# A change to a kernel

A Trainium2 kernel in raw Bass. Each change is traced through the code before it is run; then its result is given, and at the end why.

## The inputs

The reference program's inputs, by name, type and shape:

~~~text
L0_attn_hidden_states: float32 [4, 1024, 256]
L0_attn_in_proj_w: float32 [256, 1024]
L0_attn_conv_w: float32 [512, 4]
L0_attn_conv_b: float32 [512]
L0_attn_x_proj_w: float32 [512, 96]
L0_attn_dt_proj_w: float32 [64, 512]
L0_attn_dt_bias: float32 [512]
L0_attn_A_log: float32 [512, 16]
L0_attn_D_param: float32 [512]
L0_attn_out_proj_w: float32 [512, 256]
L0_ffn_gate_w: float32 [8, 256]
L0_ffn_gate_b: float32 [8]
L0_ffn_w1: float32 [8, 256, 512]
L0_ffn_b1: float32 [8, 512]
L0_ffn_w2: float32 [8, 512, 256]
L0_ffn_b2: float32 [8, 256]
L1_attn_Wqa: float32 [256, 64]
L1_attn_Wqb: float32 [64, 256]
L1_attn_Wkva: float32 [256, 32]
L1_attn_Wkvb: float32 [32, 128]
L1_attn_Wout: float32 [256, 256]
L1_attn_bout: float32 [256]
L1_ffn_gate_w: float32 [256, 8]
L1_ffn_w1: float32 [8, 256, 1024]
L1_ffn_w2: float32 [8, 1024, 256]
~~~

## The kernel

This version passes the check below. Parts that the changes do not touch are left out, as marked.

~~~python
from contextlib import ExitStack
import numpy as np
import concourse.bass as bass
from concourse import mybir
F32 = mybir.dt.float32
BF16 = mybir.dt.bfloat16
I32 = mybir.dt.int32
ALU = mybir.AluOpType
ACT = mybir.ActivationFunctionType
AX = mybir.AxisListType.X
P = 128
BANK = 512
BATCH, SEQ, DM = 4, 1024, 256
TOK = BATCH * SEQ
NT = TOK // P
TPB = SEQ // P
KC = DM // P
LN_EPS = 1e-5
DI, NST, NTAP, RANK = 512, 16, 4, 64
MT = DI // P
NBC = 2 * NST
XD = RANK + NBC
# ... lines 23 to 30 stand in the diff
    def __init__(self, n, name, pairs):
        self.loaded, self.pairs = n.sem(f"{name}_loaded"), pairs
        self.total = 16 * len(pairs)
    def start(self, sp):
        for dst, src in self.pairs:
# ... lines 36 to 42 left out
def layernorm_transpose(nc, stage, g, xnT, xn_all, load_from=None, rows_to=None, zero=(), ahead=()):
    with ExitStack() as ctx:
        n = Names(nc, ctx, stage)
# ... lines 46 to 53 left out
        if zero:
            zeros = n.sb("zeros", [P, max(rows.shape[-1] for rows in zero)])
        X, PS, ident = g["X"], g["PS"], g["ident"]
        block = ctx.enter_context(nc.Block())
# ... lines 58 to 60 left out
        def _(sp):
# ... lines 62 to 64 left out
            if load_from is not None:
                rows = load_from.rearrange("b (t p) c -> p (b t) c", p=P)
                for i in range(4):
                    sp.dma_start(X[:, i * QT:(i + 1) * QT, :], rows[:, i * QT:(i + 1) * QT, :]).then_inc(x_in[i], 16)
            for loads in ahead:
                loads.start(sp)
            for rows in zero:
                sp.wait_ge(zero_made, 1)
                sp.dma_start(rows, zeros[:, 0:rows.shape[-1]]).then_inc(zero_out, 16)
# ... lines 74 to 87 left out
        def turned(pair):
            return xnT[:, :, bass.ds(pair * 2 * P, 2 * P)].rearrange("p k (t x) -> p k t x", t=2)
# ... lines 90 to 92 left out
        def _(dve):
            def chain(half):
                at = slice(half * HT, (half + 1) * HT)
# ... lines 96 to 104 left out
                dve.tensor_scalar(var[:, at], var[:, at], 1.0 / DM, LN_EPS, ALU.mult, ALU.add).then_inc(small, 1)
# ... lines 106 to 113 left out
            for half in range(2):
                for i in (2 * half, 2 * half + 1):
                    if load_from is not None:
# ... lines 117 to 131 left out
        def _(act):
            for half in range(2):
                at = slice(half * HT, (half + 1) * HT)
# ... lines 135 to 161 left out
CH = 512
NCH = TOK // CH
HB = SEQ // CH
# ... lines 165 to 178 left out
def mamba_front(nc, g, xnT, bc_parts, dram, weights, ahead):
    with ExitStack() as ctx:
        n = Names(nc, ctx, "front")
        PS = g["PS"]
        w_in, w_x, w_dt, taps, cbias, loads = weights
        XS = 4
        xpad = n.sb("xpad", [P, MT, NTAP - 1 + SEQ])
# ... lines 186 to 207 left out
        block = ctx.enter_context(nc.Block())
        NIN, CBANK, DTBANK = 3, 3, 4
        def head(q):
            return q < NCH
        def mid(q):
            return 0 <= q - 1 < NCH
        def tail(q):
            return 0 <= q - 2 < NCH
        STEPS = range(NCH + 2)
        PLACES = []
        for q in range(NCH + 1):
# ... lines 219 to 224 left out
        def _(sp):
            ahead.start(sp)
# ... lines 227 to 245 left out
            for s in range(XS):
                sp.wait_ge(out_x[s], 16 * (NCH // XS))
            for s in range(2):
                sp.wait_ge(out_z[s], 16 * (NCH // 2))
                sp.wait_ge(out_bc[s], 16 * (NCH // 2))
            sp.wait_ge(out_dt, 16 * NCH)
            sp.wait_ge(out_du, 16 * NCH)
        @block.tensor
        def _(pe):
# ... lines 255 to 266 left out
            def in_proj(kind, q, m):
                bank_free(kind, q, m)
                col = m if kind == "x" else MT + m
                for k in range(KC):
                    mm = pe.matmul(PS[:, bank_of(kind, q, m), :], w_in[:, k, col * P:(col + 1) * P],
                                   xnT[:, k, q * CH:(q + 1) * CH], start=k == 0, stop=k == KC - 1)
# ... lines 273 to 369 left out
        def _(dve):
# ... lines 371 to 409 left out
            def split_bc(c):
                at = slice(c * CH, (c + 1) * CH)
# ... lines 412 to 431 left out
        def _(pool):
            for c in range(NCH):
# ... lines 434 to 443 left out
def scan_weights(n, g):
# ... lines 445 to 447 left out
    w_out = n.sb("w_out", [P, MT, DM])
    loads = Loads(n, "scan", [(a_neg[:, :, :], g["a_log"].rearrange("(m p) s -> p m s", p=P)),
                              (d_par[:, :], g["d_par"].rearrange("(m p) -> p m", p=P)),
                              (w_out[:, :, :], g["w_out"].rearrange("(m p) c -> p m c", p=P)),
                              (rows_of[:, :], g["c_rows_of"])])
    return rows_of, a_neg, d_par, w_out, loads
def mamba_scan(nc, g, bc_parts, dram, weights):
    with ExitStack() as ctx:
        n = Names(nc, ctx, "scan")
        PS, X, ident = g["PS"], g["X"], g["ident"]
        rows_of, a_neg, d_par, w_out, loads = weights
# ... lines 459 to 463 left out
        dt, du = n.sb("dt", [P, 2, SEQ]), n.sb("du", [P, 2, SEQ])
        xc, zs = n.sb("xc", [P, SEQ]), n.sb("zs", [P, SEQ])
        c_all = n.sb("c_all", [P, NST, SEQ])
        b_all = n.sb("b_all", [P, NP, SEQ])
        dA, h = (n.sb(x, [P, 2, SEQ]) for x in ("dA", "h"))
        dBu = n.sb("dBu", [P, SEQ])
        hC = n.sb("hC", [P, NHC, SEQ])
        yz = n.sb("yz", [P, MT, SEQ])
# ... lines 472 to 481 left out
        block = ctx.enter_context(nc.Block())
        YB, OB = 4, 6
        LAG = 3
        HALVES = SEQ // BANK
# ... lines 486 to 508 left out
        def _(sp):
            def rows(r, b):
                return dram["bc"][r:r + 1, bass.ds(b * SEQ, SEQ)].to_broadcast([P, SEQ])
            def load_c(b, s):
                sp.dma_start(c_all[:, s, :], rows(NST + s, b)).then_inc(c_in[s], 16)
            def load_b(b, i):
                sp.dma_start(b_all[:, i, :], rows(POOL_S[i], b)).then_inc(b_in[i], 16)
# ... lines 516 to 547 left out
        def _(pe):
# ... lines 549 to 567 left out
            def out_proj(b, i, half):
# ... lines 569 to 574 left out
                for m in range(half * MT // 2, (half + 1) * MT // 2):
                    mm = pe.matmul(PS[:, OB + i % 2, 0:DM], yz[:, m, i * P:(i + 1) * P], w_out[:, m, :],
# ... lines 577 to 615 left out
        def _(dve):
# ... lines 617 to 652 left out
            def add_out(b, i):
                k = b * TPB + i
                dve.wait_ge(out_psum, k + 1)
                dve.tensor_tensor(X[:, k, :], X[:, k, :], PS[:, OB + i % 2, 0:DM], ALU.add).then_inc(out_added, 1)
            def group(b, m, first, last, out):
                before = (b, m - 1) if m else (b - 1, MT - 1)
                for s in range(NST):
# ... lines 660 to 662 left out
                    step = out_step(m, s, out)
                    if step and step[1]:
                        add_out(b - 1, step[0])
# ... lines 666 to 712 left out
def expert_probs(nc, stage, g, xnT, weights, probs):
    with ExitStack() as ctx:
        n = Names(nc, ctx, stage)
        PS, ident = g["PS"], g["ident"]
        w, bias_sb, loads = weights
# ... lines 718 to 720 left out
        ROUNDS = NCH // CG
        lt_psum, lt_copied, tok_psum, step, exps = (n.sem(x) for x in ("lt_psum", "lt_copied", "tok_psum", "step", "exps"))
        block = ctx.enter_context(nc.Block())
        TC = CH // P
        @block.tensor
        def _(pe):
            loads.wait(pe)
            for r in range(ROUNDS):
                for k in range(KC):
                    for j in range(CG):
                        mm = pe.matmul(PS[j * GW:(j + 1) * GW, r, :], w[:, k, :],
                                       xnT[:, k, (r * CG + j) * CH:(r * CG + j + 1) * CH],
# ... lines 733 to 741 left out
        def _(act):
# ... lines 743 to 745 left out
            act.wait_ge(step, ROUNDS + 2)
            act.activation(probs[:, :, :], probs[:, :, :], ACT.Exp).then_inc(exps, 1)
        @block.vector
        def _(dve):
            loads.wait(dve)
            for r in range(ROUNDS):
# ... lines 752 to 754 left out
                if not biased:
                    dve.tensor_copy(dst, src).then_inc(step, 1)
                else:
                    dve.tensor_tensor(dst, src, bias_sb[:, None, None, :].to_broadcast([P, CG, TC, NE]),
                                      ALU.add).then_inc(step, 1)
            dve.wait_ge(step, ROUNDS)
            dve.tensor_reduce(top[:, :], probs[:, :, :], AX, ALU.max).then_inc(step, 1)
            dve.wait_ge(step, ROUNDS + 1)
            dve.tensor_tensor(probs[:, :, :], probs[:, :, :], top[:, :, None].to_broadcast([P, NT, NE]),
                              ALU.subtract).then_inc(step, 1)
            dve.wait_ge(exps, 1)
            dve.tensor_reduce(total[:, :], probs[:, :, :], AX, ALU.add).then_inc(step, 1)
            dve.wait_ge(step, ROUNDS + 3)
            dve.reciprocal(total[:, :], total[:, :]).then_inc(step, 1)
            dve.wait_ge(step, ROUNDS + 4)
            dve.tensor_tensor(probs[:, :, :], probs[:, :, :], total[:, :, None].to_broadcast([P, NT, NE]),
                              ALU.mult).then_inc(step, 1)
            dve.wait_ge(step, ROUNDS + 5)
# ... lines 773 to 776 left out
ROW = DM + NE
def top2_weights(n, g):
    HC = HID1 // P
    w1, w2 = n.sb("w1", [P, KC, NE * HID1]), n.sb("w2", [P, HC, NE * DM])
    b1, b2 = n.sb("b1", [P, NE * HID1]), n.sb("b2", [P, NE * DM])
    pairs = [(w[:, k, :].rearrange("p (e h) -> p e h", e=NE), src[:, k * P:(k + 1) * P, :].rearrange("e p h -> p e h"))
             for w, src, slices in ((w1, g["e1_w1"], KC), (w2, g["e1_w2"], HC)) for k in range(slices)]
    pairs += [(b[:, :], src.rearrange("e h -> (e h)")[None, :].to_broadcast(b.shape))
# ... lines 785 to 798 left out
def route_top2(nc, g, probs, ids, owner, xn_rows, x_loads, consts, ahead):
    with ExitStack() as ctx:
        n = Names(nc, ctx, "route")
        PS = g["PS"]
        order, before_p, tile_no, tile_start, lanes, own, from_end, loads = consts
# ... lines 804 to 828 left out
        block = ctx.enter_context(nc.Block())
# ... lines 830 to 832 left out
        def _(sp):
            sp.dma_start(xn_rows[0:TOK, DM:ROW].rearrange("(t p) e -> p t e", p=P), probs[:, :, :]).then_inc(gates_out, 16)
            ahead.start(sp)
# ... lines 836 to 838 left out
        def _(dve):
# ... lines 840 to 887 left out
            for i in range(MARK_STEPS):
                at = slice(i * TM, (i + 1) * TM)
# ... lines 890 to 923 left out
def experts_top2(nc, g, weights, ids, owner, xn_rows, x_rows):
    with ExitStack() as ctx:
        n = Names(nc, ctx, "ffn1")
        PS, ident = g["PS"], g["ident"]
        w1, w2, b1, b2, loads = weights
# ... lines 929 to 934 left out
        sum_ = n.sb("sum", [P, 2, DM])
        y = n.sb("y", [P, NX, DM])
# ... lines 937 to 940 left out
        block = ctx.enter_context(nc.Block())
# ... lines 942 to 960 left out
        def _(pe):
# ... lines 962 to 985 left out
            def down(i, s):
# ... lines 987 to 990 left out
                for c in range(HC):
                    mm = pe.matmul(PS[:, YB + s % 2, 0:DM], hidT[:, s % 2, c, :], w2[:, c, bass.ds(e * DM, DM)],
# ... lines 993 to 1012 left out
        def _(act):
            def body(i, s, first, ahead):
                if ahead:
# ... lines 1016 to 1031 left out
        def _(dve):
# ... lines 1033 to 1040 left out
            def body(i, s, first, ahead):
                if ahead:
# ... lines 1043 to 1045 left out
                dve.tensor_tensor(sum_[:, s % 2, :], PS[:, YB + s % 2, 0:DM], b2[:, bass.ds(e * DM, DM)], ALU.add).then_inc(biased, 1)
# ... lines 1047 to 1049 left out
                dve.tensor_scalar(y[:, s, :], sum_[:, s % 2, :], xg[:, s, bass.ds(e + DM, 1)], None, ALU.mult).then_inc(y_ready, 1)
# ... lines 1051 to 1060 left out
NH, NKV, HD = 16, 4, 16
QL, KVL = 64, 32
LOW = QL + KVL
GH = NH // NKV
NQK = NH + NKV
PARTS = 3
VW = 32
BIG = -1e30
def project_weights(n, g):
    w_low = n.sb("w_low", [P, KC, LOW])
    w_up = n.sb("w_up", [LOW, NH * HD + NKV * HD * 2])
    cos = n.sb("cos", [P, TPB, HD])
    sin = n.sb("sin", [P, TPB, HD // 2])
    loads = Loads(n, "proj", [(w_low[:, :, 0:QL], g["wqa"].rearrange("(k p) n -> p k n", p=P)),
                              (w_low[:, :, QL:LOW], g["wkva"].rearrange("(k p) n -> p k n", p=P)),
                              (w_up[0:QL, 0:NH * HD], g["wqb"]), (w_up[QL:LOW, NH * HD:], g["wkvb"]),
                              (w_up[0:QL, NH * HD:], g["c_zeros"][0:QL, 0:NKV * HD * 2]),
                              (w_up[QL:LOW, 0:NH * HD], g["c_zeros"][QL:LOW, :]),
# ... lines 1079 to 1085 stand in the diff
        TC = CH // P
        w_low, w_up, cos, sin, loads = weights
        low = n.sb("low", [LOW, 2, CH])
        qk = n.sb("qk", [P, 2, TC, NQK, HD])
        turned = n.sb("turned", [P, 2, 2, TC, NQK, HD // 2])
        rq = n.sb("rq", [P, 2, TC, NQK, HD])
# ... lines 1092 to 1104 stand in the diff
            step(1, 1, True, True, True)
            with eng.Fori(1, NCH // 2) as it:
                step(2 * it, 0, True, True, False)
                step(2 * it + 1, 1, True, True, False)
            step(NCH, 0, False, True, False)
        @block.sync
        def _(sp):
            ahead.start(sp)
            def step(q, s, head, tail, first):
                if tail:
                    sp.wait_ge(part_dve, 2 * NB3 * q)
                    at = bass.ds((q - 1) * CH, CH)
                    for blk in range(2):
                        sp.dma_start(q_dram[:, blk * P:(blk + 1) * P, at].rearrange("n p t -> p n t"),
# ... lines 1119 to 1125 stand in the diff
        def _(pe):
            loads.wait(pe)
            def step(q, s, head, tail, first):
                if head:
                    if not (first and s == 0):
                        pe.wait_ge(low_copied, q)
                    for k in range(KC):
                        mm = pe.matmul(PS[0:LOW, LB, :], w_low[:, k, :], xnT[:, k, bass.ds(q * CH, CH)],
                                       start=k == 0, stop=k == KC - 1)
                    mm.then_inc(low_psum, 1)
                if head:
                    pe.wait_ge(low_copied, q + 1)
                    for i in range(TC):
                        if not (first and s == 0 and i < 2):
                            pe.wait_ge(up_copied, 3 * (TC * q + i - 1))
                        pe.matmul(PS[:, UB + i % 2, 0:w_up.shape[1]], low[:, s, i * P:(i + 1) * P], w_up[:, :],
                                  start=True, stop=True).then_inc(up_psum, 1)
                if tail:
                    pe.wait_ge(roped, 2 * q)
                    if not (first and s == 1):
                        pe.wait_ge(part_dve, 2 * NB3 * (q - 1))
                    for blk in range(NB3):
                        rows = rows_of_block[blk]
                        for i in range(TC):
                            mm = pe.transpose(PS[0:rows, TB + blk, i * P:(i + 1) * P],
                                              rq[:, 1 - s, i, blk * 8:blk * 8 + rows // HD, :].rearrange("p h d -> p (h d)"),
                                              ident[:, :])
                        mm.then_inc(t_psum, 1)
            steps(pe, step)
        @block.scalar
        def _(act):
            act.wait_ge(v_set, 1)
            def step(q, s, head, tail, first):
                if head:
                    act.wait_ge(low_psum, q + 1)
                    if not first:
                        act.wait_ge(up_psum, TC * (q - 1))
                    act.activation(low[:, s, :], PS[0:LOW, LB, :], ACT.Copy).then_inc(low_copied, 1)
                if head:
                    if not first:
                        act.wait_ge(turned_done, 2 * (q - 1))
                        act.wait_ge(cos_done, q - 1)
                    for i in range(TC):
                        act.wait_ge(up_psum, TC * q + i + 1)
                        bank = PS[:, UB + i % 2, :]
                        kv = bank[:, NH * HD:NH * HD + NKV * HD * 2].rearrange("p (h d z) -> p h d z", h=NKV, z=2)
                        act.activation(qk[:, s, i, 0:NH, :], bank[:, 0:NH * HD].rearrange("p (h d) -> p h d", h=NH),
                                       ACT.Copy, scale=HD ** -0.5).then_inc(up_copied, 1)
                        act.activation(qk[:, s, i, NH:NQK, :], kv[:, :, :, 0], ACT.Copy).then_inc(up_copied, 1)
                        act.activation(v_all[:, q * TC + i, :, 0:HD], kv[:, :, :, 1], ACT.Copy).then_inc(up_copied, 1)
                if tail:
                    for blk in range(NB3):
                        rows = rows_of_block[blk]
                        act.wait_ge(t_psum, NB3 * (q - 1) + blk + 1)
                        if blk == 0 and not first:
                            act.wait_ge(out_sem[1 - s], 8 * NB3 * (q - 2 + s))
                        act.activation(parts[0:rows, 1 - s, blk, 0, :], PS[0:rows, TB + blk, :], ACT.Copy).then_inc(part_act, 1)
                    for blk in range(NB3):
                        rows = rows_of_block[blk]
                        act.wait_ge(part_dve, 2 * NB3 * (q - 1) + blk + 1)
                        act.activation(parts[0:rows, 1 - s, blk, 1, :], rest[0:rows, blk, :], ACT.Copy).then_inc(part_act, 1)
            steps(act, step)
        @block.vector
        def _(dve):
            loads.wait(dve)
            def step(q, s, head, tail, first):
                if tail:
                    for blk in range(NB3):
                        rows = rows_of_block[blk]
                        dve.wait_ge(part_act, 2 * NB3 * (q - 1) + blk + 1)
                        dve.tensor_tensor(rest[0:rows, blk, :], PS[0:rows, TB + blk, :], parts[0:rows, 1 - s, blk, 0, :],
                                          ALU.subtract).then_inc(part_dve, 1)
                if head:
                    full = [P, TC, NQK, HD]
                    dve.wait_ge(up_copied, 3 * TC * (q + 1))
                    if not first:
                        dve.wait_ge(t_psum, NB3 * (q - 1))
                    dve.tensor_tensor(rq[:, s, :, :, :], qk[:, s, :, :, :],
                                      cos[:, s * TC:(s + 1) * TC, None, :].to_broadcast(full), ALU.mult).then_inc(cos_done, 1)
                    pairs = rq[:, s, :, :, :].rearrange("p t h (d z) -> p t h d z", z=2)
                    dve.wait_ge(cos_done, q + 1)
                    for z, op in ((0, ALU.subtract), (1, ALU.add)):
                        dve.wait_ge(turned_done, 2 * q + z + 1)
                        dve.tensor_tensor(pairs[:, :, :, :, z], pairs[:, :, :, :, z], turned[:, s, z, :, :, :],
                                          op).then_inc(roped, 1)
                if tail:
                    for blk in range(NB3):
                        rows = rows_of_block[blk]
                        dve.wait_ge(part_act, 2 * NB3 * (q - 1) + NB3 + blk + 1)
                        dve.tensor_tensor(parts[0:rows, 1 - s, blk, 2, :], rest[0:rows, blk, :], parts[0:rows, 1 - s, blk, 1, :],
                                          ALU.subtract).then_inc(part_dve, 1)
            steps(dve, step)
        @block.gpsimd
        def _(pool):
# ... lines 1220 to 1225 stand in the diff
                    pool.wait_ge(up_copied, 3 * TC * (q + 1))
                    if not first:
                        pool.wait_ge(roped, 2 * (q - 1))
                    pairs = qk[:, s, :, :, :].rearrange("p t h (d z) -> p t h d z", z=2)
                    for z in range(2):
                        pool.tensor_tensor(turned[:, s, z, :, :, :], pairs[:, :, :, :, 1 - z],
                                           sin[:, s * TC:(s + 1) * TC, None, :].to_broadcast([P, TC, NQK, HD // 2]),
                                           ALU.mult).then_inc(turned_done, 1)
            steps(pool, step)
QPART = (0, 0, 1, 1, 0, 2)
KPART = (0, 1, 0, 1, 2, 0)
KR = HD * len(QPART)
KM = KR + PARTS
KB = SEQ // P
NU = BATCH * NKV
STEPS = [(0, kb) for kb in range(KB // 2)] + [(1, kb) for kb in range(KB)]
NSTEP = len(STEPS)
PIECES = [
    [(0, 0, 0, 4, P), (1, 0, 0, 2, 2 * P), (1, 0, 2, 2, 2 * P)] + [(t, 0, j, 1, (t + 1) * P) for t in (2, 3) for j in range(GH)],
    [(4, 0, j, 1, BANK) for j in range(GH)] + [(4, 1, 0, 4, P)] +
    [(5, 0, j, 1, BANK) for j in range(GH)] + [(5, 1, 0, 2, 2 * P), (5, 1, 2, 2, 2 * P)] +
    [(t, part, j, 1, min((t + 1) * P - part * BANK, BANK)) for t in (6, 7) for part in range(2) for j in range(GH)],
# ... lines 1248 to 1261 left out
    out, at = [], 0
# ... lines 1263 to 1268 left out
def schedule():
# ... lines 1270 to 1272 left out
    in_order = fill + [e for unit in units for step in unit for slot in step for e in slot] + ending
    return fill, units, ending, {e: k for k, e in enumerate(in_order)}
def attention_weights(n, g):
    mask_f = n.sb("mask_f", [P, P])
    bout = n.sb("bout", [P, DM])
# ... lines 1278 to 1284 stand in the diff
        mask_f, bout, loads = weights
# ... lines 1286 to 1293 stand in the diff
        m_hi = n.sb("m_hi", [P, 2, GH, HK])
        m_rest = n.sb("m_rest", [GH * HK, P])
# ... lines 1296 to 1302 stand in the diff
        st_made, pt_made, pv_done, ot_copied = (n.sem(x) for x in ("st_made", "pt_made", "pv_done", "ot_copied"))
        m_whole, m_cut, m_out, m_step = (n.sem(x) for x in ("m_whole", "m_cut", "m_out", "m_step"))
        o_step = n.sem("o_step")
        future_cut = n.sem("future_cut")
        block = ctx.enter_context(nc.Block())
# ... lines 1308 to 1312 left out
        def cuts_through(w, x):
            return 2 * (w * KB + sum(on_diagonal(y) for y in range(x + 1)))
        def first_column(x):
            h, kb = STEPS[x]
# ... lines 1317 to 1331 stand in the diff
                sp.dma_start(m_dram[b, kv, h, :, :].rearrange("n (r p) -> r n p", p=P), m_parts[:, :, :]).then_inc(m_out, 16)
# ... lines 1333 to 1340 stand in the diff
                send_maxima(w, 1)
# ... lines 1342 to 1348 stand in the diff
        @block.gpsimd
        def _(pool):
            loads.wait(pool)
            for w in range(NU):
# ... lines 1353 to 1357 left out
                            pool.affine_select(own, own, pattern=[[0, 2], [1, P]], compare_op=ALU.is_ge, fill=0.0, base=0,
                                               channel_multiplier=-1).then_inc(future_cut, 1)
                for t in (2 * w, 2 * w + 1):
                    pool.tensor_tensor(X[:, t, :], X[:, t, :], bout[:, :], ALU.add).then_inc(x_biased, 1)
# ... lines 1362 to 1368 stand in the diff
                    pe.wait_ge(q_in[kv], 16 * 2 * len(QPART) * (b + 1))
                tile, part, j0, nj, width = PIECES[h][i]
                k0, diagonal = part * BANK, (tile + 1) * P - part * BANK <= BANK
                for z in range(nj):
                    at = z * width
                    mm = pe.matmul(PS[:, k % NSB, at:at + width], Q[0:KR, kv, j0 + z, tile * P:(tile + 1) * P],
                                   K[0:KR, kv, k0:k0 + width], start=True, stop=not diagonal, skip_group_check=True)
# ... lines 1376 to 1379 left out
            def turn_maxima(w, h, k):
# ... lines 1381 to 1384 left out
                pe.transpose(PS[0:GH * HK, k % NSB, 0:P], m_lo[:, w % 2, h, :, :].rearrange("p j i -> p (j i)"),
# ... lines 1386 to 1403 left out
            def scores_t(w, x, pair):
                (b, kv), (h, kb) = divmod(w, NKV), STEPS[x]
                num = 2 * (NSTEP * w + x) + pair
                if kb == 0 and pair == 0:
                    pe.wait_ge(m_in[kv], 16 * (2 * b + h + 1))
# ... lines 1409 to 1411 left out
                for z in range(2):
                    mm = pe.matmul(PS[:, ST + 2 * pair + z, 0:BANK - lo], K[:, kv, kb * P:(kb + 1) * P],
                                   Q[:, kv, 2 * pair + z, h * BANK + lo:(h + 1) * BANK],
                                   start=True, stop=True, skip_group_check=True)
                mm.then_inc(st_made, 1)
            def weigh_v(w, x):
                (b, kv), (h, kb) = divmod(w, NKV), STEPS[x]
# ... lines 1419 to 1425 left out
                for j in range(GH):
                    mm = pe.matmul(PS[j * VW:(j + 1) * VW, OB, lo:BANK], v_all[:, b * KB + kb, kv, :],
# ... lines 1428 to 1445 left out
        def _(act):
# ... lines 1447 to 1461 left out
                    if x == 0 and w:
                        copy_out(w - 1, 1)
                    if x == HK:
                        copy_out(w, 0)
# ... lines 1466 to 1476 stand in the diff
                dve.tensor_reduce(dst, PS[:, k % NSB, 0:nj * width].rearrange("p (j x) -> p j x", j=nj), AX, ALU.max
                                  ).then_inc(piece_read, 1)
            def whole(w, k):
                dve.wait_ge(piece_read, k + 1)
                dve.tensor_tensor(m_lo[:, w % 2, 1, :, :], m_lo[:, w % 2, 1, :, :], m_hi[:, w % 2, :, :],
                                  ALU.max).then_inc(m_whole, 1)
            def cut(w, h, k):
                turn = 2 * w + h
                src = PS[0:GH * HK, k % NSB, 0:P]
# ... lines 1486 to 1495 left out
            def divide_out(w, h, k):
                b, kv = divmod(w, NKV)
                src = PS[:, k % NSB, :].rearrange("p (i j c) -> p i j c", i=4, j=GH)
                to = slice(h * 4, h * 4 + 4)
                tiles = slice(b * KB + h * 4, b * KB + h * 4 + 4)
                dve.reciprocal(inv[:, to, :], src[:, :, :, HD]).then_inc(o_step, 1)
                dve.wait_ge(o_step, 2 * w + h + 1)
                dve.tensor_tensor(o_all[:, tiles, kv * GH * HD:(kv + 1) * GH * HD].rearrange("p i (j d) -> p i j d", j=GH),
                                  src[:, :, :, 0:HD], inv[:, to, :, None].to_broadcast([P, 4, GH, HD]),
# ... lines 1505 to 1523 left out
def project_layernorm(nc, g, o_all, w_out, xnT, xn_all, rows_to, ahead):
    with ExitStack() as ctx:
        n = Names(nc, ctx, "oln")
# ... lines 1527 to 1534 left out
        block = ctx.enter_context(nc.Block())
# ... lines 1536 to 1542 left out
        def turned(pair):
            return xnT[:, :, pair * 2 * P:(pair + 1) * 2 * P].rearrange("p k (t x) -> p k t x", t=2)
# ... lines 1545 to 1553 left out
        def _(sp):
            for loads in ahead:
# ... lines 1556 to 1565 left out
        def _(pe):
            def turn_o(t):
                if t >= 2:
                    pe.wait_ge(oT_copied, t - 1)
                for c in range(KC):
                    mm = pe.transpose(PS[:, OTB + t % 2, c * P:(c + 1) * P], o_all[:, t, c * P:(c + 1) * P], ident[:, :])
                mm.then_inc(oT_psum, 1)
            def project(t):
# ... lines 1574 to 1576 left out
                for c in range(KC):
                    mm = pe.matmul(PS[:, OB + t % 2, 0:DM], oT[:, t % 2, c, :], w_out[:, c, :], start=c == 0, stop=c == KC - 1)
# ... lines 1579 to 1604 left out
        def _(act):
# ... lines 1606 to 1611 left out
            def root(half):
                at = slice(half * HT, (half + 1) * HT)
# ... lines 1614 to 1636 left out
        def _(dve):
            def add_o(t):
                dve.wait_ge(o_psum, t + 1)
                dve.tensor_tensor(X[:, t, :], X[:, t, :], PS[:, OB + t % 2, 0:DM], ALU.add).then_inc(o_added, 1)
# ... lines 1641 to 1643 left out
            def chain(half):
                at = slice(half * HT, (half + 1) * HT)
# ... lines 1646 to 1654 left out
                dve.tensor_scalar(var[:, at], var[:, at], 1.0 / DM, LN_EPS, ALU.mult, ALU.add).then_inc(small, 1)
# ... lines 1656 to 1658 left out
            def finish(half):
                at = slice(half * HT, (half + 1) * HT)
# ... lines 1661 to 1698 left out
CAP = 2 * SEQ // NE
# ... lines 1700 to 1713 left out
def choose_tokens(nc, g, probs, lane, vals, out_rows, consts):
    with ExitStack() as ctx:
        n = Names(nc, ctx, "choose")
        PS, X = g["PS"], g["X"]
        before_f, digit_i, digit_f, place, loads = consts
# ... lines 1719 to 1733 left out
        block = ctx.enter_context(nc.Block())
# ... lines 1735 to 1752 left out
        def _(dve):
# ... lines 1754 to 1797 left out
            for z in range(2):
                at = slice(z * NT * NE, (z + 1) * NT * NE)
# ... lines 1800 to 1805 left out
            for z in range(2):
                at = slice(z * NT * NE, (z + 1) * NT * NE)
# ... lines 1808 to 1826 left out
def experts_lists(nc, g, lane, vals, xn_rows, out_rows):
    with ExitStack() as ctx:
        n = Names(nc, ctx, "ffn2")
# ... lines 1830 to 1833 left out
        w1, w2 = n.sb("w1", [P, 2, KC, HID2]), n.sb("w2", [P, 2, HC, DM])
# ... lines 1835 to 1841 left out
        xg = n.sb("xg", [P, PAIRS, UT, DM])
        xgT = n.sb("xgT", [P, PAIRS, KC, UT * P])
        hT = n.sb("hT", [P, PAIRS, HC, UT * P])
        y = n.sb("y", [P, PAIRS, UT, DM])
# ... lines 1846 to 1852 left out
        block = ctx.enter_context(nc.Block())
# ... lines 1854 to 1856 left out
        def _(sp):
            sp.dma_start(lanes[:, :], g["c_lanes"]).then_inc(consts_in, 16)
            sp.dma_start(base[:, :, :], g["c_base"].rearrange("p (b h) -> p b h", b=BATCH)).then_inc(consts_in, 16)
            def load(e, s, first):
                if not first:
                    sp.wait_ge(h_psum, UH * PAIRS * (e - 1))
                sp.dma_start(w1[:, s, :, :], g["e2_w1"][bass.ds(e, 1), :, :].rearrange("e (k p) h -> p (e k) h", p=P)
                             ).then_inc(w1_in[s], 16)
                if not first:
                    sp.wait_ge(y_psum, 2 * PAIRS * (e - 1))
                sp.dma_start(w2[:, s, :, :], g["e2_w2"][bass.ds(e, 1), :, :].rearrange("e (c p) h -> p (e c) h", p=P)
                             ).then_inc(w2_in[s], 16)
            body_order(sp, NE, 2, lambda e, s, first, last: load(e, s, first))
# ... lines 1870 to 1901 left out
        def _(pe):
# ... lines 1903 to 1932 left out
            def down(e, s, pr, z, first, between):
# ... lines 1934 to 1940 left out
                for hf in range(HALF):
                    j = z * HALF + hf
                    for c in range(HC):
                        mm = pe.matmul(PS[:, YB + z, hf * DM:(hf + 1) * DM], hT[:, pr, c, j * P:(j + 1) * P], w2[:, s, c, :],
# ... lines 1945 to 2002 left out
        def _(dve):
# ... lines 2004 to 2026 left out
            def body(e, s, first, last):
                for pr in range(PAIRS):
                    if pr == 1 and not last:
                        lists(e + 2, False)
                    for z in range(2):
# ... lines 2032 to 2035 left out
                        dve.tensor_tensor(y[:, pr, z * HALF:(z + 1) * HALF, :], PS[:, YB + z, :].rearrange("p (h c) -> p h c", h=HALF),
                                          gates[:, bass.ds(e, 1), b, :].rearrange("p e h -> p (e h)")[:, :, None]
                                          .to_broadcast([P, HALF, DM]), ALU.mult).then_inc(y_ready, 1)
# ... lines 2039 to 2043 left out
INPUTS = {
    "x": "L0_attn_hidden_states", "w_in": "L0_attn_in_proj_w", "conv_w": "L0_attn_conv_w", "conv_b": "L0_attn_conv_b",
    "w_x": "L0_attn_x_proj_w", "w_dt": "L0_attn_dt_proj_w", "dt_bias": "L0_attn_dt_bias", "a_log": "L0_attn_A_log",
    "d_par": "L0_attn_D_param", "w_out": "L0_attn_out_proj_w",
# ... lines 2048 to 2059 left out
def constants():
    r = np.arange(3 * NBC) % NBC
    e, p = np.arange(NE), np.arange(P)
    rows = lambda v: np.ascontiguousarray(np.broadcast_to(v, (P, v.size)), dtype=np.float32)
    freq = (1.0 / np.float32(10000.0) ** (np.arange(0, HD, 2, dtype=np.float32) / np.float32(HD))).astype(np.float32)
    angle = np.arange(SEQ, dtype=np.float32)[:, None] * freq[None, :]
    ones = 4 ** np.arange(DIGITS - 1, -1, -1)
    hidden = np.where(p[None, :] > p[:, None], BIG, 0.0)
    return {
# ... lines 2069 to 2071 left out
        "c_zeros": np.zeros((P, NH * HD), np.float32),
        "c_ident": np.eye(P, dtype=np.float32),
        "c_rows_of": (r[:, None] == np.arange(NBC)[None, :]).astype(np.float32),
        "c_order": rows(NE - e),
        "c_before_p": (p[:, None] < p[None, :]).astype(np.float32),
        "c_tile_no": rows(np.arange(SLOT_TILES)),
        "c_tile_start": rows(np.arange(NT) * P),
        "c_digit_i": np.ascontiguousarray(np.broadcast_to(np.outer(ones, [1, 2, 3]).reshape(-1), (P, DIGITS * TRIALS)),
                                          dtype=np.int32),
        "c_digit_f": rows(ones),
        "c_place": np.concatenate([np.broadcast_to(p[:, None], (P, NT)), rows(np.arange(NT) % TPB)], axis=1).astype(np.float32),
        "c_lanes": rows(p),
        "c_own": np.ascontiguousarray(p[:, None], dtype=np.float32),
        "c_from_end": rows(np.arange(NT) - NT),
        "c_base": rows(np.repeat(np.arange(BATCH) * SEQ, HALF)),
    }
def scratch(nc, name, shape, dt=F32):
    return nc.dram_tensor(f"scratch_{name}", shape, dt).ap()
def mamba_layer(nc, g, load_from=None):
    dram = {k: scratch(nc, k, [BATCH, MT, P, SEQ]) for k in ("dt", "du", "x", "z")}
    dram["bc"] = scratch(nc, "bc", [NBC, TOK])
    with ExitStack() as whole:
        nm = Names(nc, whole, "mamba")
        bc_parts = nm.sb("bc_parts", [3 * NBC, TOK], BF16)
        for_scan = scan_weights(nm, g)
        with ExitStack() as front:
            nf = Names(nc, front, "mamba")
            xnT = nf.sb("xnT", [P, KC, TOK])
            for_front = front_weights(nf, g)
            with ExitStack() as rows:
                xn_all = Names(nc, rows, "mamba").sb("xn_all", [P, NT, DM])
                layernorm_transpose(nc, "ln0", g, xnT, xn_all, load_from=load_from, ahead=for_front[-1:])
            mamba_front(nc, g, xnT, bc_parts, dram, for_front, for_scan[-1])
        mamba_scan(nc, g, bc_parts, dram, for_scan)
def top2_layer(nc, g, load_from=None):
    xn_rows = scratch(nc, "xn_gates", [TOK + P, ROW])
    x_rows = scratch(nc, "x_rows", [TOK + P, DM])
    with ExitStack() as whole:
        nm = Names(nc, whole, "moe1")
        ids = nm.sb("ids", [P, SLOT_TILES], I32)
        owner = nm.sb("owner", [P, SLOT_TILES], I32)
        weights = top2_weights(nm, g)
        x_loads = Loads(nm, "x", [(x_rows[0:TOK, :].rearrange("(t p) c -> p t c", p=P), g["X"][:, :, :]) if load_from is None
                                  else (x_rows[0:TOK, :], load_from.rearrange("b t c -> (b t) c"))])
        with ExitStack() as routing:
            nr = Names(nc, routing, "moe1r")
            probs = nr.sb("probs", [P, NT, NE])
            consts = route_consts(nr, g)
            with ExitStack() as rows:
                nx = Names(nc, rows, "moe1r")
                gate = gate_weights(nx, g["gate1"], g["gate1_b"])
                xnT = nx.sb("xnT", [P, KC, TOK])
                xn_all = nx.sb("xn_all", [P, NT, DM])
                layernorm_transpose(nc, "ln1", g, xnT, xn_all, load_from=load_from, rows_to=xn_rows[0:TOK, 0:DM],
                                    zero=(xn_rows[TOK:TOK + P, :], x_rows[TOK:TOK + P, :]),
                                    ahead=(gate[-1], consts[-1], x_loads))
                expert_probs(nc, "probs1", g, xnT, gate, probs)
# ... lines 2129 to 2141 stand in the diff
            xnT = nf.sb("xnT", [P, KC, TOK])
            for_project = project_weights(nf, g)
# ... lines 2144 to 2151 stand in the diff
    with ExitStack() as whole:
        nm = Names(nc, whole, "moe2")
        lane = nm.sb("lane", [P, NT, NE])
        vals = nm.sb("vals", [P, NT, NE, HALF, VALS], BF16)
        with ExitStack() as routing:
            nr = Names(nc, routing, "moe2r")
            xnT = nr.sb("xnT", [P, KC, TOK])
            xn_all = nr.sb("xn_all", [P, NT, DM])
            probs = nr.sb("probs", [P, NT, NE])
            gate, consts = gate_weights(nr, g["gate2"]), choose_consts(nr, g)
            project_layernorm(nc, g, o_all, w_out, xnT, xn_all, xn_rows, ahead=(gate[-1], consts[-1]))
            expert_probs(nc, "probs2", g, xnT, gate, probs)
            choose_tokens(nc, g, probs, lane, vals, out_rows, consts)
        experts_lists(nc, g, lane, vals, xn_rows, out_rows)
def shared(nc, ctx, g):
    n = Names(nc, ctx, "all")
    g = dict(g)
    ctx.enter_context(nc.allow_non_contiguous_dma(reason="per-channel vectors of a few hundred values"))
    g["PS"] = ctx.enter_context(nc.psum_tensor("banks", [P, 8, BANK], F32))
    g["X"] = n.sb("X", [P, NT, DM])
# ... lines 2172 to 2174 left out
    return g
def program(nc, g, out):
    with ExitStack() as ctx:
        g = shared(nc, ctx, g)
        with nc.cleanup_on_exit():
# ... lines 2180 to 2189 stand in the diff
    import concourse.bacc as bacc
    from concourse.bass_utils import run_bass_kernel_spmd
    arrays = relayout({short: np.ascontiguousarray(inputs[name]) for short, name in INPUTS.items()})
    arrays.update(constants())
    nc = bacc.Bacc("TRN2", target_bir_lowering=False, num_devices=1)
    feeds, aps = {}, {}
    for short, a in arrays.items():
        feeds[f"in_{short}"] = a
        aps[short] = nc.dram_tensor(f"in_{short}", a.shape, mybir.dt.from_np(a.dtype), kind="ExternalInput").ap()
    out = nc.dram_tensor("out", (BATCH, SEQ, DM), F32, kind="ExternalOutput").ap()
    program(nc, aps, out)
    return run_bass_kernel_spmd(nc, [feeds], core_ids=[0]).results[0]["out"]
~~~

## The check

Each version is built for the chip and then run in the instruction-level simulator with its race detector on. The run must end, and the outputs must be finite and agree with the reference within bounds. A version can fail by a data race, a semaphore race, a deadlock, NaN or inf, wrong values, a read of memory that it has not written, or a refusal by the build. The simulator fills memory that was never written with NaN and refuses most reads of bytes that still belong to an earlier tile.

## Change 1, to the kernel above

~~~diff
--- before.py
+++ after.py
@@ -23,8 +23,8 @@
 class Names:
     def __init__(self, nc, ctx, stage):
         self.nc, self.ctx, self.stage = nc, ctx, stage
-    def sb(self, name, shape, dt=F32):
-        return self.ctx.enter_context(self.nc.sbuf_tensor(f"{self.stage}_{name}", shape, dt))
+    def sb(self, name, shape, dt=F32, side=None):
+        return self.ctx.enter_context(self.nc.sbuf_tensor(f"{self.stage}_{name}", shape, dt, side=side))
     def sem(self, name):
         return self.nc.alloc_semaphore(name=f"{self.stage}_{name}")
 class Loads:
@@ -1079,7 +1079,7 @@
                               (cos[:, :, :], g["c_cos"].rearrange("(t p) d -> p t d", p=P)),
                               (sin[:, :, :], g["c_sin"].rearrange("(t p) d -> p t d", p=P))])
     return w_low, w_up, cos, sin, loads
-def attn_project(nc, g, xnT, v_all, q_dram, k_dram, weights, ahead):
+def attn_project(nc, g, xnT, v_all, heads, q_dram, k_dram, weights, ahead):
     with ExitStack() as ctx:
         n = Names(nc, ctx, "proj")
         PS, ident = g["PS"], g["ident"]
@@ -1092,13 +1092,14 @@
         NB3 = 3
         rest = n.sb("rest", [P, NB3, CH])
         parts = n.sb("parts", [P, 2, NB3, PARTS, CH], BF16)
-        v_zero, v_set = n.sem("v_zero"), n.sem("v_set")
+        v_zero, v_set, k_set = n.sem("v_zero"), n.sem("v_set"), n.sem("k_set")
         low_psum, low_copied, up_psum, up_copied, turned_done, roped = (
             n.sem(x) for x in ("low_psum", "low_copied", "up_psum", "up_copied", "turned_done", "roped"))
         t_psum, part_act, part_dve, out_sem = n.sem("t_psum"), n.sem("part_act"), n.sem("part_dve"), [n.sem(f"out_parts{i}") for i in range(2)]
         cos_done = n.sem("cos_done")
         block = ctx.enter_context(nc.Block())
         LB, UB, TB = 0, 1, 3
+        HEAD_LOAD = 4
         rows_of_block = [P, P, NKV * HD]
         def steps(eng, step):
             step(0, 0, True, False, True)
@@ -1119,7 +1120,13 @@
                                      parts[:, 1 - s, blk, :, :]).then_inc(out_sem[1 - s], 16)
                     sp.dma_start(k_dram[:, :, at].rearrange("n p t -> p n t"),
                                  parts[0:NKV * HD, 1 - s, 2, :, :]).then_inc(out_sem[1 - s], 16)
-            steps(sp, step)
+            for q in range(NCH + 1):
+                step(q, q % 2, q < NCH, q > 0, q < 2)
+                if q == HEAD_LOAD:
+                    for s in range(2):
+                        sp.wait_ge(out_sem[s], 16 * NB3)
+                if HEAD_LOAD <= q < HEAD_LOAD + NKV - 1:
+                    load_heads(sp, heads, q_dram, k_dram, q - HEAD_LOAD)
             for s in range(2):
                 sp.wait_ge(out_sem[s], 8 * NB3 * NCH)
         @block.tensor
@@ -1220,6 +1227,9 @@
             pool.memset(v_all[:, :, :, :], 0.0).then_inc(v_zero, 1)
             pool.wait_ge(v_zero, 1)
             pool.memset(v_all[:, :, :, HD:HD + 1], 1.0).then_inc(v_set, 1)
+            pool.wait_ge(v_set, 1)
+            pool.memset(heads[1][KR:KM, :, :], 1.0).then_inc(k_set, 1)
+            pool.wait_ge(k_set, 1)
             loads.wait(pool)
             def step(q, s, head, tail, first):
                 if head:
@@ -1278,7 +1288,17 @@
     loads = Loads(n, "attn", [(mask_f[:, :], g["c_mask"]),
                               (bout[:, :], g["bout"][None, :].to_broadcast([P, DM]))])
     return mask_f, bout, loads
-def attention(nc, g, v_all, o_all, w_out, q_dram, k_dram, m_dram, weights):
+def load_heads(sp, heads, q_dram, k_dram, w):
+    Q, K, q_in = heads
+    b, kv = divmod(w, NKV)
+    for r in range(len(QPART)):
+        rows = slice(r * HD, (r + 1) * HD)
+        sp.dma_start(Q[rows, kv, :, :],
+                     q_dram[QPART[r], kv * GH * HD:(kv + 1) * GH * HD, b * SEQ:(b + 1) * SEQ]
+                     .rearrange("(h d) t -> d h t", d=HD)).then_inc(q_in[kv], 16)
+        sp.dma_start(K[rows, kv, :], k_dram[KPART[r], kv * HD:(kv + 1) * HD, b * SEQ:(b + 1) * SEQ]
+                     ).then_inc(q_in[kv], 16)
+def attention(nc, g, v_all, heads, o_all, w_out, q_dram, k_dram, m_dram, weights):
     with ExitStack() as ctx:
         n = Names(nc, ctx, "attn")
         PS, X, ident = g["PS"], g["X"], g["ident"]
@@ -1286,8 +1306,7 @@
         mask = n.sb("mask", [P, P], BF16)
         ident_b = n.sb("ident_b", [P, P], BF16)
         HK = KB // 2
-        Q = n.sb("Q", [KM, NKV, GH, SEQ], BF16)
-        K = n.sb("K", [KM, NKV, SEQ], BF16)
+        Q, K, q_in = heads
         pt = n.sb("pt", [P, 4, GH, BANK])
         ot = n.sb("ot", [P, SEQ])
         m_lo = n.sb("m_lo", [P, 2, 2, GH, HK])
@@ -1296,7 +1315,6 @@
         m_parts = n.sb("m_parts", [GH * HK, PARTS, P], BF16)
         inv = n.sb("inv", [P, KB, GH])
         consts = n.sem("consts")
-        q_in = [n.sem(f"q_in{i}") for i in range(NKV)]
         m_in = [n.sem(f"m_in{i}") for i in range(NKV)]
         x_biased, w_loaded = n.sem("x_biased"), n.sem("w_loaded")
         piece_made, piece_read = n.sem("piece_made"), n.sem("piece_read")
@@ -1317,15 +1335,6 @@
             return max(0, kb * P - h * BANK)
         @block.sync
         def _(sp):
-            def load(w):
-                b, kv = divmod(w, NKV)
-                for r in range(len(QPART)):
-                    rows = slice(r * HD, (r + 1) * HD)
-                    sp.dma_start(Q[rows, kv, :, :],
-                                 q_dram[QPART[r], kv * GH * HD:(kv + 1) * GH * HD, b * SEQ:(b + 1) * SEQ]
-                                 .rearrange("(h d) t -> d h t", d=HD)).then_inc(q_in[kv], 16)
-                    sp.dma_start(K[rows, kv, :], k_dram[KPART[r], kv * HD:(kv + 1) * HD, b * SEQ:(b + 1) * SEQ]
-                                 ).then_inc(q_in[kv], 16)
             def send_maxima(w, h):
                 b, kv = divmod(w, NKV)
                 sp.wait_ge(m_cut, 2 * w + h + 1)
@@ -1333,8 +1342,6 @@
                 sp.wait_ge(m_out, 16 * (2 * w + h + 1))
                 sp.dma_start(Q[KR:KM, kv, :, h * BANK:(h + 1) * BANK],
                              m_dram[b, kv, h, :, :].rearrange("n (j t) -> n j t", j=GH)).then_inc(m_in[kv], 16)
-            for w in range(NKV - 1):
-                load(w)
             send_maxima(0, 0)
             sp.dma_start(w_out[:, :, :], g["wout"].rearrange("(k p) c -> p k c", p=P)).then_inc(w_loaded, 16)
             for w in range(NU):
@@ -1342,7 +1349,7 @@
                 if w + NKV - 1 < NU:
                     if w:
                         sp.wait_ge(st_made, 2 * NSTEP * w)
-                    load(w + NKV - 1)
+                    load_heads(sp, heads, q_dram, k_dram, w + NKV - 1)
                 if w + 1 < NU:
                     send_maxima(w + 1, 0)
             sp.wait_ge(w_loaded, 16)
@@ -1362,7 +1369,7 @@
         @block.tensor
         def _(pe):
             loads.wait(pe)
-            pe.wait_ge(consts, 3)
+            pe.wait_ge(consts, 2)
             def maxima_scores(w, h, i, k):
                 b, kv = divmod(w, NKV)
                 if (h, i) == (0, 0):
@@ -1466,11 +1473,10 @@
             copy_out(NU - 1, 1)
         @block.vector
         def _(dve):
-            dve.memset(K[KR:KM, :, :], 1.0).then_inc(consts, 1)
             dve.tensor_copy(ident_b[:, :], ident[:, :]).then_inc(consts, 1)
             loads.wait(dve)
             dve.tensor_copy(mask[:, :], mask_f[:, :]).then_inc(consts, 1)
-            dve.wait_ge(consts, 3)
+            dve.wait_ge(consts, 2)
             def take_max(w, h, i, k):
                 tile, part, j0, nj, width = PIECES[h][i]
                 dst = m_hi[:, w % 2, j0:j0 + nj, tile - HK] if part else m_lo[:, w % 2, h, j0:j0 + nj, tile % HK]
@@ -2129,13 +2135,17 @@
             route_top2(nc, g, probs, ids, owner, xn_rows, x_loads, consts, weights[-1])
         experts_top2(nc, g, weights, ids, owner, xn_rows, x_rows)
     return x_rows[0:TOK, :].rearrange("(b t) c -> b t c", b=BATCH)
-def attention_layer(nc, g, o_all, w_out, load_from=None):
+def attention_layer(nc, g, load_from=None):
     q_dram = scratch(nc, "q", [PARTS, NH * HD, TOK], BF16)
     k_dram = scratch(nc, "k", [PARTS, NKV * HD, TOK], BF16)
     m_dram = scratch(nc, "m", [BATCH, NKV, 2, PARTS, GH * BANK], BF16)
     with ExitStack() as whole:
         na = Names(nc, whole, "attn")
         v_all = na.sb("v_all", [P, NT, NKV, VW])
+        Q = na.sb("Q", [KM, NKV, GH, SEQ], BF16)
+        K = na.sb("K", [KM, NKV, SEQ], BF16)
+        q_in = [na.sem(f"q_in{i}") for i in range(NKV)]
+        heads = (Q, K, q_in)
         for_attention = attention_weights(na, g)
         with ExitStack() as front:
             nf = Names(nc, front, "attn")
@@ -2144,8 +2154,11 @@
             with ExitStack() as rows:
                 xn_all = Names(nc, rows, "attn").sb("xn_all", [P, NT, DM])
                 layernorm_transpose(nc, "ln2", g, xnT, xn_all, load_from=load_from, ahead=for_project[-1:])
-            attn_project(nc, g, xnT, v_all, q_dram, k_dram, for_project, for_attention[-1])
-        attention(nc, g, v_all, o_all, w_out, q_dram, k_dram, m_dram, for_attention)
+            attn_project(nc, g, xnT, v_all, heads, q_dram, k_dram, for_project, for_attention[-1])
+        o_all = nc.alloc_sbuf_tensor("attn_o_all", [P, NT, DM], F32, side="right")
+        w_out = nc.alloc_sbuf_tensor("attn_w_out", [P, KC, DM], F32, side="right")
+        attention(nc, g, v_all, heads, o_all, w_out, q_dram, k_dram, m_dram, for_attention)
+    return o_all, w_out
 def lists_layer(nc, g, o_all, w_out, out):
     xn_rows = scratch(nc, "xn_rows", [TOK, DM])
     out_rows = out.rearrange("b t c -> (b t) c")
@@ -2180,10 +2193,8 @@
             mamba_layer(nc, g, load_from=g["x"])
         with nc.cleanup_on_exit():
             x = top2_layer(nc, g)
-        o_all = Names(nc, ctx, "attn").sb("o_all", [P, NT, DM])
-        w_out = Names(nc, ctx, "attn").sb("w_out", [P, KC, DM])
         with nc.cleanup_on_exit():
-            attention_layer(nc, g, o_all, w_out, load_from=x)
+            o_all, w_out = attention_layer(nc, g, load_from=x)
         with nc.cleanup_on_exit():
             lists_layer(nc, g, o_all, w_out, out)
 def kernel(**inputs):
~~~

### Trace

1. The diff, hunk by hunk.
- `Names.sb` gains `side=None`, passed to `sbuf_tensor`.
- `attn_project` takes `heads`, adds semaphore `k_set` and `HEAD_LOAD = 4`.
- Its sync stream unrolls the chunk loop, waits on `out_sem` and calls `load_heads` for w = 0, 1, 2.
- Its gpsimd stream memsets `heads[1][KR:KM]`.
- `load_heads` becomes a module function; `attention` takes `heads`.
- `Q`, `K` and `q_in` leave `attention` and are created in `attention_layer`.
- The local `load` and the three early loads leave `attention`'s sync stream; the later call is renamed.
- The DVE memset of `K` goes; `consts` waits drop from 3 to 2 on PE and DVE.
- `o_all` and `w_out` are allocated with `side="right"` after `attn_project`, and are returned to `program`.

2. Unrolled sync loop. The other engines run `steps`: (0,0,T,F,T), (1,1,T,T,T), pairs for `it` = 1..3, then (NCH,0,F,T,F). NCH = 4096/512 = 8. The new call `step(q, q % 2, q < NCH, q > 0, q < 2)` gives q=0 (0,T,F,T), q=1 (1,T,T,T), q=4 (0,T,T,F), q=7 (1,T,T,F), q=8 (0,F,T,F). The sequences are identical. With integer q, `bass.ds((q - 1) * CH, CH)` names the same columns. The final wait `8 * NB3 * NCH` = 192 equals four chunks per slot times three DMAs times 16.

3. Does the wait before `load_heads` cover batch 0? Batch 0 is columns 0:1024, chunks 0 and 1. Chunk 0 leaves at q=1 on `out_sem[0]`, chunk 1 at q=2 on `out_sem[1]`, each with two query DMAs and one key DMA, 48 in all. At q=4, chunk 3 has been issued and the stream waits for 48 on each semaphore. Chunks 2 and 3 use the same two semaphores, so can their partial increments fill the 48 while chunk 0 is unfinished? The Trainium skill's DMA page warns of precisely this for two DMAs sharing a semaphore.

4. Test of that question. Chunk 2 is issued only after `sp.wait_ge(part_dve, 2 * NB3 * q)` with q=3, which is 18. Those DVE increments need `part_act` of chunk 2. Before writing chunk 2's first part, ACT runs `act.wait_ge(out_sem[1 - s], 8 * NB3 * (q - 2 + s))` with q=3, s=1: `out_sem[0]` at 24·2 = 48. Only chunk 0 can have supplied that 48, since chunk 2 is not yet issued. For chunk 3, q=4, s=0 gives `out_sem[1]` at 24·2 = 48, again before issue. So both semaphores stand at 48 or more from the right chunks before any later increment exists. The new waits cannot be met by the wrong increments, and cannot block either.

5. DRAM overlap. w = 0, 1, 2 give b = 0 and kv = 0, 1, 2, issued after q = 4, 5, 6. They read columns 0:1024. DMAs still in flight are chunks 2 and 3 (1024:2048) and then 4 onward (2048 up). The ranges are disjoint, and the waits put chunks 0 and 1 before the reads. w=3 is read in `attention`, after the closing 192 waits.

6. `K` ones. KR = 16·6 = 96, KM = 99. The Pool memset covers partitions 96:99 of a BF16 SBUF tensor; the head DMAs write `K[rows]` with rows below 96. No bytes are shared. GPSIMD may write SBUF; it is only barred from PSUM. The memset increments `k_set`, and Pool waits for it before its loop and so before the block closes. The PE reads `K[:, kv, ...]` in the next block. The added `wait_ge(v_set, 1)` follows its own producer. Thus `consts` need no longer stand for this write.

7. `consts`. The remaining increments are `ident_b` and `mask`, two in total; the waits for 2 in PE and DVE match both. A third waiter still at 3 would hang; the ACT stream's opening is left out, and the printed lines show only the two waits, both altered.

8. `Q` rows and `q_in`. The PE's `maxima_scores` reads `Q[0:KR...]` after `q_in[kv] >= 16 * 2 * len(QPART) * (b + 1)` = 192(b+1). `load_heads` issues 12 DMAs of 16 on `q_in[kv]`, 192. First trip: w=0 gives `q_in[0]` = 192. w=3 comes from `attention`'s loop at w=0. At w=1 the wait `st_made` for 2·NSTEP precedes w=4, which overwrites slot kv=0 after its last transposed-score use. At the last trips, w + 3 < 16 stops loading. Rows 96:99 of `Q` still come from `send_maxima`, gated by `m_in`. Nothing needs the early loads finished at the end of the project block; the buffers and semaphores live in `whole`, inside one `cleanup_on_exit`.

9. Is memory of `Q` and `K` shared with anything live during the front? They are opened before the `front` and `rows` stacks, so xnT, xn_all and projection buffers lie elsewhere. Nobody reads them before the loads.

10. Space in `attn_project`, KiB per partition: X 32, ident 0.5, v_all 16, Q 32, K 8, mask_f and bout 1.5, xnT 32, weights about 3, low 4, qk 10, turned 10, rq 10, rest 6, parts 18. That is about 183 of the 208 that the Trainium skill's SBUF page leaves. In the layernorm, xn_all 32 replaces the 58 of projection buffers, about 157 plus unprinted temporaries. Net growth there is 40 − 34 = 6 KiB. In `attention` the contents are the same tensors as before.

11. `o_all` and `w_out`. They are made after `front` closes, so the right end may overlie freed projection buffers, such as `parts`. Are those still being read? The sync stream's closing waits for 192 on both `out_sem` finish the reads. First writers: the `w_out` DMA in `attention` and `divide_out`, then `project_layernorm` reads them. `attention`'s own buffers are allocated afterwards, on the left by default. The right-hand side keeps them out of the left stack that `whole` unwinds.

12. A remaining point is that the pair is now allocated inside `cleanup_on_exit` and used after it. What that context releases is not printed. The use of `alloc_sbuf_tensor` without an exit stack matches a lifetime beyond `whole`. Names `attn_o_all`, `attn_w_out`, `attn_Q`, `attn_K`, `attn_q_in0..3` occur once each, as `attention` dropped its own.

13. Weighing. The riskiest new access is the head load from `q_dram` at q=4 while later chunks share its semaphores; it closes on ACT's wait `8 * NB3 * (q - 2 + s)` combined with the sync wait on `part_dve`. The moved ones in `K` close on `pool.wait_ge(k_set, 1)`. No fault follows from the printed lines; the residue of doubt is the builder's handling of `side` and of cleanup. The forecast is a pass.

Verdict before the run: it passes the check (chance of passing: 84 in 100).

### Result

The version passed the check.

## Why change 1 passed

A near version failed with a data race:

~~~text
RaceCondition: Serialization hazard (Pool instruction with Q7 core 6 writing SBUF partitions 96-111 then Pool instruction with Q7 core 0 writing SBUF partitions 96-111): the earlier instruction is Pool instruction #536 and engine Pool is only synchronized with Pool instructions through #535 when the current instruction issues; two Q7 cores both reading, or both writing, the same 16 SBUF partitions at the same time can corrupt data and hang the Pool engine (seen on trn2 hardware). Make the Pool engine wait for the earlier instruction's completion before it issues the current one.
Earlier instruction:
[cut]
~~~

From that version to this one:

~~~diff
--- before.py
+++ after.py
@@ -1228,5 +1228,7 @@
             pool.wait_ge(v_zero, 1)
             pool.memset(v_all[:, :, :, HD:HD + 1], 1.0).then_inc(v_set, 1)
+            pool.wait_ge(v_set, 1)
             pool.memset(heads[1][KR:KM, :, :], 1.0).then_inc(k_set, 1)
+            pool.wait_ge(k_set, 1)
             loads.wait(pool)
             def step(q, s, head, tail, first):
@@ -2134,5 +2136,5 @@
         experts_top2(nc, g, weights, ids, owner, xn_rows, x_rows)
     return x_rows[0:TOK, :].rearrange("(b t) c -> b t c", b=BATCH)
-def attention_layer(nc, g, outputs, load_from=None):
+def attention_layer(nc, g, load_from=None):
     q_dram = scratch(nc, "q", [PARTS, NH * HD, TOK], BF16)
     k_dram = scratch(nc, "k", [PARTS, NKV * HD, TOK], BF16)
@@ -2192,7 +2194,6 @@
         with nc.cleanup_on_exit():
             x = top2_layer(nc, g)
-        outputs = Names(nc, ctx, "attn")
         with nc.cleanup_on_exit():
-            o_all, w_out = attention_layer(nc, g, outputs, load_from=x)
+            o_all, w_out = attention_layer(nc, g, load_from=x)
         with nc.cleanup_on_exit():
             lists_layer(nc, g, o_all, w_out, out)
~~~

The change could most easily have broken in Pool's start-up. `pool.memset(v_all[:, :, :, HD:HD + 1], 1.0).then_inc(v_set, 1)` starts at partition 0, so Q7 core 6 writes partitions 96-111. `pool.memset(heads[1][KR:KM, :, :], 1.0)` starts at KR = 96. Cores count from the operand's start, so core 0 writes its three partitions, 96 to 98. The tensors share no bytes; the cores share the partition group.

The rule comes from the message: two cores both writing the same 16 partitions must be separated by a wait or an explicit drain that covers the earlier instruction's completion. The Trainium skill's GPSIMD page agrees that consecutive Pool instructions are no barrier between cores.

The near version lacked `pool.wait_ge(v_set, 1)`. Its message names core 6, then core 0, on partitions 96-111, with Pool synchronized only through #535. Likely #535 is the `v_all` zero memset, covered by `pool.wait_ge(v_zero, 1)`, and #536 is the ones memset.

The other added line, `pool.wait_ge(k_set, 1)`, separates the `K` memset from the `turned` writes, which start at partition 0 and put core 6 back on 96-111. Omitting that line alone is not run. The remaining lines of the diff drop the argument `outputs`, which the body of `attention_layer` does not use. In the kernel before the change the DVE wrote these ones, so Pool had no such pair.

On a chip. No chip run of this version is shown, and a pass in the simulator leaves that open.

The trace in hindsight. The forecast was right. Step 4 decided the DRAM hand-over soundly: 18 on `part_dve`, then ACT's waits at 48 on each `out_sem` before chunks 2 and 3 can issue.

Step 6 is incomplete. It notes that the `v_set` wait "follows its own producer" and that the `K` memset and the head DMAs share no bytes, but never asks which Q7 cores write partitions 96-111, the hazard that failed the near version. Step 13 names the `k_set` wait only as ordering the ones in `K`.

Step 7 rested partly on the left-out ACT opening; step 12 on unprinted cleanup behaviour, and step 10 on unprinted temporaries. The pass settles these for the simulator: no waiter hangs, the build accepts `side`, space suffices, and `o_all` and `w_out` remain usable.

To carry over. When a memset moves to Pool and starts at a partition other than 0, count its Q7 cores from that start and check that Pool waits for completion (or drains) between it and each other Pool instruction in which another core writes the same 16 partitions, even in a different tensor.
